# A change to a kernel

A Trainium2 kernel in raw Bass. Each change is traced through the code before it is run; then its result is given, and at the end why.

## The inputs

From the reference program:

~~~python
kernel_name = 'mk_xattn_seq_d2_seqx_r2_0ebb34'
~~~

The reference program's inputs, by name, type and shape:

~~~text
x: float32 [4, 2048, 512]
ctx_1024: float32 [4, 77, 512]
L0_xattn_Wq: float32 [512, 512]
L0_xattn_Wk: float32 [512, 512]
L0_xattn_Wv: float32 [512, 512]
L0_xattn_gamma_x: float32 [512]
L0_xattn_beta_x: float32 [512]
L0_xattn_gamma_f: float32 [512]
L0_xattn_beta_f: float32 [512]
L1_xattn_W_qkv: float32 [1536, 512]
L1_xattn_b_qkv: float32 [1536]
L1_xattn_W_o: float32 [512, 512]
L1_xattn_b_o: float32 [512]
L1_xattn_ln_gamma: float32 [512]
L1_xattn_ln_beta: float32 [512]
~~~

## The kernel

This version passes the check below. Parts that the changes do not touch are left out, as marked.

~~~python
from contextlib import ExitStack
import numpy as np
import concourse.bass as bass
from concourse import mybir
F32 = mybir.dt.float32
F32R = mybir.dt.float32r
F16 = mybir.dt.float16
ALU = mybir.AluOpType
ACT = mybir.ActivationFunctionType
AX = mybir.AxisListType
P = 128
HI, LO = 0, 1
X0, X1 = 0, 1
class Order:
    def __init__(self, in_round, where, first, steady):
        self.in_round, self.where, self.first, self.steady = in_round, where, first, steady
    def done(self, kind, t, b):
        m = b + self.where[kind, t]
        if isinstance(m, int):
            return sum(len(self.in_round(i)) for i in range(self.first, m)) + self.in_round(m).index((kind, t)) + 1
        n = len(self.in_round(2))
        before = sum(len(self.in_round(i)) for i in range(self.first, 2))
        return m * n + (before - 2 * n + self.in_round(2).index((kind, t)) + 1)
    def before(self, kind, t, b):
        n = self.done(kind, t, b) - 1
        return None if isinstance(n, int) and n == 0 else n
def build(nc, x, ctx_in, ctxT_in, wq0, wk0, wv0, gx, bx, gf, bf, w1T, bq1, bk1, bv1, woT, bo, lng, lnb, out):
    B, T, D = x.shape
    C = ctx_in.shape[1]
    H = 16
    HD = D // H
    KC = D // P
    TILES = 4
    ROWS = TILES * P
    BLOCKS = B * T // ROWS
    PER_BATCH = T // ROWS
    UNITS = 2 * TILES
    GH = P // HD
    GK = GH * C
    UK = 2 * GK
    CH = -(-UK // P)
    UP = CH * P
    VW = HD + 1
    EPS = 1e-5
    SCALE = 1.0 / float(np.sqrt(np.float32(HD)))
    BC = B * C
    spans = []
    slot = 0
    for j in range(CH):
        a, b = P * j // C, min(-(-min(P * (j + 1), UK) // C), UK // C)
        spans.append((a, b, slot))
        slot += b - a
    SLOTS = slot
    RENEWALS = GH + 1
    plan = {(0, 0): ("cT2", "wo1"), (0, 1): ("xT3", "wo2"), (0, 2): ("cT3", "qb0"), (0, 3): (None, "wo3"),
            (0, 4): (None, "qb1"), (0, 5): (None, "qb2"), (0, 6): (None, "qb3"), (0, 7): ("zT0", "zT1"),
            (1, 0): ("zT2", "zT3"), (1, 1): (None, "qa0"), (1, 2): (None, "qa1"), (1, 3): ("cT0", "qa2"),
            (1, 4): (None, "wo0"), (1, 5): ("cT1", "qa3"), (1, 6): ("xT0", "xT1"), (1, 7): ("xT2", None)}
    where = {(kind, t): {"zT": -1, "qa": -1, "xT": t // 3, "qb": 1, "cT": 1 + t // 2, "wo": 1 + (t + 2) // 3}[kind]
             for kind in ("zT", "qa", "xT", "qb", "cT", "wo") for t in range(4)}
    FIRST, STEADY = -1, BLOCKS - 2
    def exists(b):
        return not isinstance(b, int) or 0 <= b < BLOCKS
    def item_at(m, layer, u, place):
        name = plan[layer, u][place]
        if name is None:
            return None
        kind, t = name[:-1], int(name[-1])
        b = m - where[kind, t]
        return (kind, t, b) if exists(b) else None
    def items_of_round(m):
        found = [item_at(m, layer, u, place) for layer in range(2) for u in range(UNITS) for place in range(2)]
        return [i[:2] for i in found if i]
    MISC = Order(items_of_round, where, FIRST, STEADY)
    SPLIT = Order(lambda m: [i for i in items_of_round(m) if i[0] != "wo"], where, FIRST, STEADY)
    def step_before(m, layer, u):
        return (m, layer, u - 1) if u else (m, 0, UNITS - 1) if layer else (m - 1, 1, UNITS - 1)
    def in_turned(kind, t, b):
        return isinstance(b, int) and (kind, t, b) in [("qa", 1, 0), ("qa", 3, 0), ("qa", 1, 1), ("qa", 3, 1)] + [
            ("wo", 2, BLOCKS - 2), ("wo", 3, BLOCKS - 2), ("qb", 2, BLOCKS - 1), ("wo", 2, BLOCKS - 1)]
    def last_in_bank(m, layer, u):
        turned_bank = in_turned(*item_at(m, layer, u, 1))
        while not isinstance(m, int) or m >= FIRST:
            m, layer, u = step_before(m, layer, u)
            if turned_bank and unit_at(m, layer, u):
                return None, unit_at(m, layer, u)
            item = item_at(m, layer, u, 1)
            if item and in_turned(*item) == turned_bank:
                return item, None
        return None, None
    def unit(layer, b, u):
        if layer == 0:
            return u + 1 if isinstance(b, int) and b == 0 else b * (2 * UNITS) + (u + 1 - UNITS)
        return b * (2 * UNITS) + (u + 1 + (UNITS if isinstance(b, int) and b == BLOCKS - 1 else 2 * UNITS))
    def unit_at(m, layer, u):
        if u < 0:
            at = (1, m - 2, u + UNITS) if layer == 0 else (0, m, u + UNITS)
        elif u < UNITS:
            at = (layer, m - layer, u)
        else:
            at = (1, m - 1, u - UNITS) if layer == 0 else (0, m + 1, u - UNITS)
        return at if exists(at[1]) else None
    def is_int(n, top):
        return isinstance(n, int) and n <= top
    ctx = ExitStack()
    with ctx:
        def sb(name, shape, dt=F32):
            return ctx.enter_context(nc.sbuf_tensor(name, shape, dt))
        def sem(name):
            return ctx.enter_context(nc.semaphore(name))
        scores = ctx.enter_context(nc.psum_tensor("scores", [P, 2, 2, 512], F32))
        turned = ctx.enter_context(nc.psum_tensor("turned", [P, 2, 512], F32))
        heads_out = ctx.enter_context(nc.psum_tensor("heads_out", [P, 512], F32))
        misc = ctx.enter_context(nc.psum_tensor("misc", [P, 512], F32))
        ident = sb("ident", [P, P])
        ones = sb("ones", [P, P])
# ... lines 117 to 131 left out
        xT = [sb(f"xT{i}", [P, KC, ROWS], F32R) for i in range(2)]
        cT = [sb(f"cT{i}", [P, KC, ROWS], F32R) for i in range(2)]
        staging = B * 2 * H * VW
        q_all = sb("q_all", [P, 2 * KC * ROWS + max(2 * KC * ROWS, staging)], F16)
# ... lines 136 to 139 left out
        probT = [[sb(f"probT{i}{s}", [P, UP], F16) for s in range(2)] for i in range(2)]
        top = sb("top", [P, 2, 8])
        rden = sb("rden", [P, 2, 8])
        stat = sb("stat", [P, TILES, 6])
# ... lines 144 to 158 left out
        s_misc = sem("misc_made")
        s_high = sem("high_taken")
        s_low = sem("low_taken")
        s_scores = sem("scores_made")
        s_top = sem("top_found")
        s_sub = sem("top_subtracted")
# ... lines 165 to 192 left out
        s_fsplit = sem("context_split")
        s_whigh = sem("weights_high")
        s_wlow = sem("weights_low")
        s_kvmade = sem("keys_values_made")
        s_kfull = sem("keys_full")
# ... lines 198 to 208 left out
        RAW = (0, 1, 0, 1, 0, 1, 1)
        wk, wv = cT, w_o
        fT = [[w_q1[i][:, :, 0:BC] for i in range(2)], [xT[i][:, :, 0:BC] for i in range(2)]]
        craw = xin
# ... lines 213 to 220 left out
        def wview(w):
            return w.rearrange("(k p) n -> p k n", p=P)
        w1v = [w1T[:, i * D:(i + 1) * D].rearrange("(k p) n -> p k n", p=P) for i in range(3)]
        jobs = [(w1v[1], None, wk), (w1v[2], None, wv), (wview(wk0), None, wk), (wview(wv0), None, wv),
                (wview(wq0), GX, w_q0), (w1v[0], None, w_q1), (wview(woT), None, w_o)]
        LAYERS = (1, 0)
        def key_bank(g):
            return scores[:, g // 2, g % 2, :]
        def value_bank(b):
            return (turned[:, 0, :], turned[:, 1, :], heads_out[:], misc[:])[b]
        def vnow(l, i, half, s, n):
            return v_now[l][:, i, half * SLOTS + s:half * SLOTS + s + n, :]
        block = ctx.enter_context(nc.Block())
        places = []
        for j, (a, b, s) in enumerate(spans):
            for h in range(a, b):
                lo, hi = max(h * C, P * j), min((h + 1) * C, P * (j + 1))
                places.append((h, s + h - a, lo - h * C, hi - h * C, lo - P * j))
        def bank_of(kind, t, b):
            u = next((u for (_, u), (at_a, _) in plan.items() if at_a == f"{kind}{t}"), None)
            if u is not None:
                return scores[:, (u + 1) % 2, 0, :]
            return turned[:, 1, :] if in_turned(kind, t, b) else misc[:]
        @block.sync
        def _(sp):
            def raw(n):
                earlier = [i for i in range(n) if RAW[i] == RAW[n]]
                if earlier:
                    sp.wait_ge(s_wlow, earlier[-1] + 1)
                sp.dma_start(w_raw[RAW[n]][:], jobs[n][0]).then_inc(s_wraw[RAW[n]], 16)
            sp.dma_start(craw[0:C, :, :], ctx_in.rearrange("b c d -> c b d")).then_inc(s_ctx, 16)
            raw(0)
# ... lines 253 to 260 left out
            raw(3)
            def place(q):
                sp.wait_ge(s_vhigh, B * (q + 1))
                sp.wait_ge(s_vlow, B * (q + 1))
                v = v_all[LAYERS[q]][:].rearrange("p b i (half s) v -> p (b i) half s v", half=2)
                src = vst.rearrange("p i (half h) v -> p i half h v", half=2)
                for h, s, a, b, p0 in places:
                    sp.dma_start(v[p0:p0 + b - a, :, :, s, :], src[a:b, :, :, h, :]).then_inc(s_place, 16)
            sp.wait_ge(s_clear, 9)
            raw(4)
            place(0)
            raw(5)
            place(1)
            for c, src in enumerate((bo, lng, lnb)):
                sp.dma_start(rows_bc[:, c, :], src.partition_broadcast(P)).then_inc(s_rows, 16)
            def load(b, t):
                if not exists(b):
                    return
                src = x_v[b * TILES + t] if isinstance(b, int) else x_v[bass.ds(b * TILES + t, 1)].squeeze(0)
                blocks = b * 16
                sp.wait_ge(s_xin[t], blocks)
                sp.wait_ge(s_z[t], blocks)
                sp.dma_start(xnew[:, t, :], src).then_inc(s_x[t], 16)
            def keep(b, t):
                if not exists(b):
                    return
                if exists(b - 1):
                    sp.wait_ge(s_x1, (b - 1) * TILES + (t + 1))
                else:
                    sp.wait_ge(s_cz, B)
                    sp.wait_ge(s_x[t], 16)
                sp.dma_start(xin[:, t, :], xnew[:, t, :]).then_inc(s_xin[t], 16)
            def store(b, t):
                if not exists(b):
                    return
                dst = out_v[b * TILES + t] if isinstance(b, int) else out_v[bass.ds(b * TILES + t, 1)].squeeze(0)
                sp.wait_ge(s_fin, b * (2 * TILES) + 2 * (t + 1))
                sp.dma_start(dst, zc[:, t, :]).then_inc(s_stored[t], 16)
            def round_(m):
                store(m - 2, 0)
                keep(m + 1, 0)
                store(m - 2, 1)
                store(m - 2, 2)
                load(m + 2, 0)
                keep(m + 1, 1)
                store(m - 2, 3)
                load(m + 2, 1)
                keep(m + 1, 2)
                load(m + 2, 2)
                keep(m + 1, 3)
                load(m + 2, 3)
# ... lines 312 to 319 left out
            for t in range(TILES):
                sp.wait_ge(s_stored[t], 16 * BLOCKS)
        @block.gpsimd
        def _(pool):
# ... lines 324 to 331 left out
            def norm_steps(mean, var, r, sh, signal, before):
                n, w = var.shape
                pool.tensor_tensor(r, var, eps[0:n, 0:w], ALU.add).then_inc(signal, 1)
                pool.wait_ge(signal, before + 1)
                pool.tensor_tensor(r, r, minus_half[0:n, 0:w], ALU.pow).then_inc(signal, 1)
                pool.wait_ge(signal, before + 2)
                pool.tensor_tensor(sh, mean, r, ALU.mult).then_inc(signal, 1)
                pool.wait_ge(signal, before + 3)
                pool.tensor_tensor(sh, zero[0:n, 0:w], sh, ALU.subtract).then_inc(signal, 1)
# ... lines 341 to 351 left out
            def norm_columns(stats, r, sh, t, signal, before):
                norm_steps(stats[:, t, 0:1], stats[:, t, 1:2], r[:, t:t + 1], sh[:, t:t + 1], signal, before)
            def x_columns(b, t):
                if exists(b):
                    pool.wait_ge(s_stat, b * (2 * TILES) + 2 * (t + 1))
                    norm_columns(mv, rstd, shift, t, s_rs, b * (4 * TILES) + 4 * t)
            def last_columns(b, t):
                if exists(b):
                    pool.wait_ge(s_stat2, b * (2 * TILES) + 2 * (t + 1))
                    norm_columns(mv2, rstd2, shift2, t, s_rs2, b * (4 * TILES) + 4 * t)
            def add_x(b, t):
                if exists(b):
                    pool.wait_ge(s_xin[t], b * 16 + 16)
                    pool.wait_ge(s_norm, unit(0, b, 2 * t + 1))
                    pool.tensor_tensor(x1[:, t, :], x1[:, t, :], xin[:, t, :], ALU.add).then_inc(s_x1, 1)
            def bias_x1(b, t):
                if not exists(b):
                    return
                if isinstance(b, int) and b == 0:
                    pool.wait_ge(s_rows, 16 * 4)
                    pool.wait_ge(s_wlow, len(jobs))
                pool.wait_ge(s_x1, b * TILES + (t + 1))
                if exists(b - 1):
                    pool.wait_ge(s_low, MISC.done("wo", t, b - 1))
                pool.tensor_tensor(x1b[:, t, :], x1[:, t, :], rows_bc[:, 0, :], ALU.add).then_inc(s_x1b, 1)
            def finish(b, t):
                if not exists(b):
                    return
                n = b * (2 * TILES) + 2 * t
                r = zc[:, t, :]
                pool.wait_ge(s_applied, b * TILES + (t + 1))
                pool.tensor_tensor(r, r, rows_bc[:, 1, :], ALU.mult).then_inc(s_fin, 1)
                pool.wait_ge(s_fin, n + 1)
                pool.tensor_tensor(r, r, rows_bc[:, 2, :], ALU.add).then_inc(s_fin, 1)
            def round_(m):
                if is_int(m, 0):
                    for t in range(3):
                        x_columns(m + 1, t)
                bias_x1(m - 1, 1)
                bias_x1(m - 1, 2)
                last_columns(m - 2, 1)
                add_x(m, 0)
                last_columns(m - 2, 2)
                finish(m - 2, 1)
                bias_x1(m - 1, 3)
                last_columns(m - 2, 3)
                finish(m - 2, 2)
                add_x(m, 1)
                x_columns(m + 1, 3)
                finish(m - 2, 3)
                add_x(m, 2)
                add_x(m, 3)
                if not is_int(m, -1):
                    for t in range(3):
                        x_columns(m + 2, t)
                bias_x1(m, 0)
                last_columns(m - 1, 0)
                finish(m - 1, 0)
            for m in range(FIRST, 2):
                round_(m)
            with pool.Fori(2, STEADY) as m:
                round_(m)
            for m in range(STEADY, BLOCKS + 2):
                round_(m)
        def project(pe, dst, w, act, g, midway=lambda: None):
            n = 0
            for k in range(KC):
                if k == KC // 2:
                    midway()
                for a, b in ((HI, HI), (HI, LO), (LO, HI)):
                    mm = pe.matmul(dst, w[a][:, k, g * P:(g + 1) * P], act[b][:, k, :],
                                   start=(n == 0), stop=(n == 3 * KC - 1))
                    n += 1
            return mm
        @block.tensor
        def _(pe):
# ... lines 428 to 452 left out
                                           start=(n == 0), stop=(n == 3 * KC - 1))
                            n += 1
                    mm.then_inc(s_kvmade, 1)
            pe.wait_ge(s_kfull, 2 * KC)
            def query_bias(g):
                if g == 0:
                    pe.wait_ge(s_cols, 16 * 6)
                    pe.wait_ge(s_wraw[0], 16 * 3)
                for k in range(KC):
                    mm = pe.matmul(key_bank(1)[:, g:g + 1], w_raw[0][:, k, g * P:(g + 1) * P], cols[:, BX, k:k + 1],
                                   start=(k == 0), stop=(k == KC - 1))
                mm.then_inc(s_bias0, 1)
            turned_from = {"zT": zc, "xT": x1, "cT": zc}
            projections = {"qa": (w_q0, xT), "qb": (w_q1, xT)}
            def do_misc(m, layer, u, place, midway=lambda: None):
                item = item_at(m, layer, u, place)
                if item is None or item[0] in turned_from:
                    midway()
                if item is None:
                    return
                kind, t, b = item
                bank = bank_of(kind, t, b)
                if place == 1:
                    last, unit_before = last_in_bank(m, layer, u)
                    if last:
                        pe.wait_ge(s_low, MISC.done(*last))
                    elif unit_before:
                        pe.wait_ge(s_plow, 2 * unit(*unit_before))
                    elif isinstance(m, int) and m == -1:
                        pe.wait_ge(s_vfull, 2 * B)
                elif unit_at(m, layer, u + 1):
                    pe.wait_ge(s_sub, unit(*unit_at(m, layer, u + 1)))
                made_from = {("qa", 0): ("zT", 3), ("qb", 0): ("xT", 3)}
                if kind == "wo":
                    pe.wait_ge(s_low, MISC.done("cT", t, b))
                elif kind == "qa" and isinstance(b, int) and b == 0 and t == 0:
                    pe.wait_ge(s_wlow, 5)
                if (kind, t) in made_from:
                    pe.wait_ge(s_low, MISC.done(*made_from[kind, t], b))
                if kind in turned_from:
                    src = turned_from[kind]
                    if kind == "zT":
                        pe.wait_ge(s_z[t], b * 16 + 16)
                    elif kind == "xT":
                        pe.wait_ge(s_x1, b * TILES + (t + 1))
                    else:
                        pe.wait_ge(s_norm, unit(1, b, 2 * t + 1))
                    for k in range(KC):
                        mm = pe.transpose(bank[:, k * P:(k + 1) * P], src[:, t, k * P:(k + 1) * P], ident[:])
                elif kind in projections:
                    if isinstance(b, int) and b == 0 and t == 0 and kind == "qb":
                        pe.wait_ge(s_wlow, 6)
                    w, act = projections[kind]
                    mm = project(pe, bank, w, act, t, midway)
                else:
                    if isinstance(b, int) and b == 0 and t == 0:
                        pe.wait_ge(s_wlow, 7)
                    n = 0
                    for k in range(KC):
                        if k == KC // 2:
                            midway()
                        for i, j in ((HI, HI), (HI, LO), (LO, HI)):
                            mm = pe.matmul(bank, cT[i][:, k, t * P:(t + 1) * P], w_o[j][:, k, :],
                                           start=(n == 0), stop=(n == 3 * KC - 1))
                            n += 1
                mm.then_inc(s_misc, 1)
            def make_scores(layer, b, u, in_bank):
                t, half = u // 2, u % 2
                n = unit(layer, b, u)
                if u < 2:
                    pe.wait_ge(s_low, MISC.done("qb" if layer else "qa", 2 * u + 1, b))
                    if u == 0:
                        pe.wait_ge(s_kv[layer], b * RENEWALS + GH)
                if not is_int(n, 2):
                    pe.wait_ge(s_sub, n - 2)
                q = qT[layer]
                if in_bank:
                    pe.wait_ge(s_low, MISC.done(*in_bank))
                for g in range(2):
                    for r, (i, j) in enumerate(((HI, HI), (HI, LO), (LO, HI))):
                        mm = pe.matmul(scores[:, half, g, 0:GK], q[i][:, 2 * half + g, t * P:(t + 1) * P],
                                       k_now[layer][:, j, 2 * half + g, :], start=(r == 0), stop=(r == 2))
                mm.then_inc(s_scores, 1)
            def turn_prob(layer, b, u):
                n = unit(layer, b, u)
                pe.wait_ge(s_exp, n)
                if not is_int(n, 1):
                    pe.wait_ge(s_plow, 2 * n - 2)
                for c in range(CH):
                    mm = pe.transpose(turned[:, c // 3, c % 3 * P:(c % 3 + 1) * P],
                                      prob[u % 2][:, c * P:(c + 1) * P], ident[:])
                    if c in (2, CH - 1):
                        mm.then_inc(s_turned, 1)
            def weigh_values(layer, b, u):
                n = unit(layer, b, u)
                if not is_int(n, 1):
                    pe.wait_ge(s_norm, n - 1)
                if u == 0:
                    pe.wait_ge(s_kv[layer], b * RENEWALS + RENEWALS)
                half, y = u % 2, heads_out
                pt = probT
                for c, (h0, h1, s) in enumerate(spans):
                    if c in (0, 3):
                        pe.wait_ge(s_plow, 2 * n - (1 if c == 0 else 0))
                    for i, j in ((HI, HI), (HI, LO), (LO, HI)):
                        mm = pe.matmul(y[:, h0 * VW:h1 * VW], pt[i][u % 2][:, c * P:(c + 1) * P],
                                       vnow(layer, j, half, s, h1 - h0),
                                       start=(c == 0 and i == HI and j == HI),
                                       stop=(c == CH - 1 and i == LO), skip_group_check=True)
                mm.then_inc(s_pv, 1)
            def round_(m):
                for layer in range(2):
                    for u in range(UNITS):
                        now, last, after_next = (unit_at(m, layer, u + i) for i in (0, -1, 2))
                        if now:
                            turn_prob(*now)
                        if last:
                            weigh_values(*last)
                        if after_next:
                            make_scores(*after_next, item_at(*step_before(m, layer, u), 0))
                        do_misc(m, layer, u, 1, midway=lambda: do_misc(m, layer, u, 0))
                        if isinstance(m, int) and m == -1 and (layer, u) in ((0, 7), (1, 0)):
                            query_bias(2 * layer)
                            query_bias(2 * layer + 1)
            for m in range(FIRST, 2):
                round_(m)
            with pe.Fori(2, STEADY) as m:
                round_(m)
            for m in range(STEADY, BLOCKS + 2):
                round_(m)
        targets = {"zT": xT, "xT": xT, "cT": cT}
        def high_low(kind, t, b, i):
            if kind in targets:
                return targets[kind][i][:, :, t * P:(t + 1) * P], bank_of(kind, t, b).rearrange("p (k r) -> p k r", k=KC)
            return qT[0 if kind == "qa" else 1][i][:, t, :], bank_of(kind, t, b)
        bias_col = {"qa": BQ0, "qb": BQ}
        @block.scalar
        def _(act):
            def weights_high(n):
                _, scale, (high, _low) = jobs[n]
                raw = w_raw[RAW[n]]
                act.wait_ge(s_wraw[RAW[n]], 16 * RAW[:n + 1].count(RAW[n]))
                if n in (2, 3, 5, 6):
                    act.wait_ge(s_kvmade, {2: KC, 3: 2 * KC, 5: 4 * KC, 6: 4 * KC}[n])
                if scale is None:
                    act.activation(high[:], raw[:], ACT.Copy).then_inc(s_whigh, 1)
                    return
                act.wait_ge(s_cols, 16 * 6)
                for k in range(KC):
                    ins = act.activation(high[:, k, :], raw[:, k, :], ACT.Copy, scale=cols[:, scale, k:k + 1])
                ins.then_inc(s_whigh, 1)
            def key_high(q, g):
                act.wait_ge(s_kfull, KC * q + g + 1)
                act.activation(k_all[LAYERS[q]][:, :, HI, g, :], kf[g % 2].rearrange("p (b c) -> p b c", b=B),
                               ACT.Copy).then_inc(s_khigh, 1)
            def value_high(q, b):
                act.wait_ge(s_vfull, B * q + b + 1)
                if q and not b:
                    act.wait_ge(s_place, 16 * len(places))
                act.activation(vst[0:C, 2 * b + HI, :, 0:HD], vf[b % 2][0:C, :].rearrange("p (h d) -> p h d", h=H),
                               ACT.Copy).then_inc(s_vhigh, 1)
            weights_high(0)
            act.wait_ge(s_crs, 4)
            for b in range(B):
                act.activation(zc[0:C, b, :], craw[0:C, b, :], ACT.Identity, bias=shift[0:C, b:b + 1],
                               scale=rstd[0:C, b:b + 1]).then_inc(s_cz, 1)
            weights_high(1)
            for g in range(KC):
                key_high(0, g)
            weights_high(2)
            for b in range(B):
                value_high(0, b)
            weights_high(3)
            for g in range(KC):
                key_high(1, g)
            weights_high(4)
            for b in range(B):
                value_high(1, b)
            def take_high(item):
                if item is None or item[0] == "wo":
                    return
                kind, t, b = item
                act.wait_ge(s_misc, MISC.done(kind, t, b))
                if kind == "qa" and isinstance(b, int) and b == 0 and t == 0:
                    act.wait_ge(s_bq0, 1)
                dst, src = high_low(kind, t, b, HI)
                if kind in bias_col:
                    act.activation(dst, src, ACT.Identity, bias=cols[:, bias_col[kind], t:t + 1]).then_inc(s_high, 1)
                else:
                    act.activation(dst, src, ACT.Copy).then_inc(s_high, 1)
            def normalise(b, t):
                if not exists(b):
                    return
                if isinstance(b, int) and b == 0:
                    act.wait_ge(s_cturn, KC)
                elif isinstance(b, int) and b <= 2:
                    act.wait_ge(s_misc, MISC.done("zT", t, b - 1))
                else:
                    act.wait_ge(s_stored[t], 16 * (b - 2))
                act.wait_ge(s_rs, b * (4 * TILES) + 4 * (t + 1))
                act.activation(zc[:, t, :], xnew[:, t, :], ACT.Identity, bias=shift[:, t:t + 1],
                               scale=rstd[:, t:t + 1]).then_inc(s_z[t], 16)
            def apply_last(b, t):
                if not exists(b):
                    return
                act.wait_ge(s_rs2, b * (4 * TILES) + 4 * (t + 1))
                act.activation(zc[:, t, :], zc[:, t, :], ACT.Identity, bias=shift2[:, t:t + 1],
                               scale=rstd2[:, t:t + 1]).then_inc(s_applied, 1)
            def renew_kv(layer, b, part):
                if not exists(b):
                    return
                n = b // PER_BATCH
                if isinstance(b, int) and b == 0:
                    act.wait_ge(s_clear, 11)
                    act.wait_ge(s_klow, 2 * KC)
                    if part == GH:
                        act.wait_ge(s_place, 16 * len(places) * 2)
                elif part == 0:
                    act.wait_ge(s_scores, unit(layer, b - 1, UNITS - 1))
                elif part == GH:
                    act.wait_ge(s_pv, unit(layer, b - 1, UNITS - 1))
                a = k_all[layer] if part < GH else v_all[layer]
                src = a[:, n] if isinstance(n, int) else a[:, bass.ds(n, 1)].squeeze(1)
                if part < GH:
                    r = slice(part * HD, (part + 1) * HD)
                    act.activation(k_now[layer][r, :, :, part * C:(part + 1) * C], src[r], ACT.Copy)\
                       .then_inc(s_kv[layer], 1)
                else:
                    act.activation(v_now[layer][:], src, ACT.Copy).then_inc(s_kv[layer], 1)
            def exponent(layer, b, u):
                act.wait_ge(s_sub, unit(layer, b, u))
                p = prob[u % 2][:, 0:UK]
                act.activation(p, p, ACT.Exp).then_inc(s_exp, 1)
            def prob_high(layer, b, u):
                for part, (a, z) in enumerate(((0, 3 * P), (3 * P, UP))):
                    act.wait_ge(s_turned, 2 * unit(layer, b, u) - 1 + part)
                    act.activation(probT[HI][u % 2][:, a:z], turned[:, part, 0:z - a], ACT.Copy).then_inc(s_phigh, 1)
            def round_(m):
                for layer in range(2):
                    for u in range(UNITS):
                        now, ahead = (unit_at(m, layer, u + i) for i in (0, 1))
                        take_high(item_at(*step_before(m, layer, u), 1))
                        if now:
                            prob_high(*now)
                        if ahead:
                            exponent(*ahead)
                        early = (layer, u) in ((0, 7), (1, 0), (1, 6), (1, 7))
                        if early:
                            take_high(item_at(m, layer, u, 0))
                        if layer == 0 and u in (3, 4, 5):
                            apply_last(m - 2, u - 2)
                        if layer == 0 and u in (5, 6):
                            normalise(m + 1, u - 5)
                        if layer == 0 and u == 6:
                            normalise(m + 1, 2)
                        if layer == 0 and u == 7:
                            normalise(m + 1, 3)
                        if layer == 1 and u == 6:
                            apply_last(m - 1, 0)
                        if layer == 0:
                            for part in {0: (0,), 1: (1, 2), 2: (3,), 4: (4,)}.get(u, ()):
                                renew_kv(1, m - 1, part)
                        else:
                            for part in {0: (0,), 1: (1,), 2: (2, 3), 4: (4,)}.get(u, ()):
                                renew_kv(0, m + 1, part)
                        if not early:
                            take_high(item_at(m, layer, u, 0))
                        if layer == 1 and isinstance(m, int) and m == 0 and u in (0, 3):
                            weights_high(5 if u == 0 else 6)
            for m in range(FIRST, 2):
                round_(m)
            with act.Fori(2, STEADY) as m:
                round_(m)
            for m in range(STEADY, BLOCKS + 2):
                round_(m)
        @block.vector
        def _(dve):
            dve.wait_ge(s_ctx, 16)
            for b in range(B):
                dve.bn_stats(stat[0:C, b, :], craw[0:C, b, :]).then_inc(s_cstat, 1)
                dve.wait_ge(s_cstat, 2 * b + 1)
                dve.bn_aggr(mv[0:C, b, :], stat[0:C, b, :]).then_inc(s_cstat, 1)
            def split_context(q):
                high, low = fT[LAYERS[q]]
                dve.tensor_copy(high, fnT).then_inc(s_fsplit, 1)
                dve.wait_ge(s_fsplit, 2 * q + 1)
                dve.tensor_tensor(low, fnT, high.bitcast(F32), ALU.subtract).then_inc(s_fsplit, 1)
            def weights_low(n):
                _, scale, (high, low) = jobs[n]
                raw = w_raw[RAW[n]]
                dve.wait_ge(s_whigh, n + 1)
                if scale is None:
                    dve.tensor_tensor(low[:], raw[:], high[:].bitcast(F32), ALU.subtract).then_inc(s_wlow, 1)
                    return
                for k in range(KC):
                    ins = dve.scalar_tensor_tensor(low[:, k, :], raw[:, k, :], cols[:, scale, k:k + 1],
                                                   high[:, k, :].bitcast(F32), ALU.mult, ALU.subtract)
                ins.then_inc(s_wlow, 1)
            def key_full(q, g):
                n = KC * q + g + 1
                dve.wait_ge(s_kvmade, 2 * KC * q + g + 1)
                if n > 2:
                    dve.wait_ge(s_klow, n - 2)
                dve.tensor_scalar(kf[g % 2], key_bank(g)[:, 0:BC], SCALE, cols[:, BKS if LAYERS[q] else ZERO, g:g + 1],
                                  ALU.mult, ALU.add).then_inc(s_kfull, 1)
            def key_low(q, g):
                n = KC * q + g + 1
                dve.wait_ge(s_kfull, n)
                dve.wait_ge(s_khigh, n)
                k = k_all[LAYERS[q]]
                dve.tensor_tensor(k[:, :, LO, g, :], kf[g % 2].rearrange("p (b c) -> p b c", b=B), k[:, :, HI, g, :],
                                  ALU.subtract).then_inc(s_klow, 1)
            def value_full(q, b):
                n = B * q + b + 1
                dve.wait_ge(s_kvmade, 2 * KC * q + KC + b + 1)
                if n > 2:
                    dve.wait_ge(s_vlow, n - 2)
                if LAYERS[q]:
                    dve.wait_ge(s_rows, 16)
                    dve.tensor_tensor(vf[b % 2][0:C, :], value_bank(b)[0:C, :], bv_bc[0:C, :],
                                      ALU.add).then_inc(s_vfull, 1)
                else:
                    dve.tensor_copy(vf[b % 2][0:C, :], value_bank(b)[0:C, :]).then_inc(s_vfull, 1)
            def value_low(q, b):
                n = B * q + b + 1
                dve.wait_ge(s_vfull, n)
                dve.wait_ge(s_vhigh, n)
                dve.tensor_tensor(vst[0:C, 2 * b + LO, :, 0:HD], vf[b % 2][0:C, :].rearrange("p (h d) -> p h d", h=H),
                                  vst[0:C, 2 * b + HI, :, 0:HD], ALU.subtract).then_inc(s_vlow, 1)
            def split_all(q, full, low):
                full(q, 0)
                for i in range(1, 4):
                    full(q, i)
                    low(q, i - 1)
                low(q, 3)
            def x_stats(b, t):
                dve.wait_ge(s_x[t], b * 16 + 16)
                if exists(b - 1):
                    dve.wait_ge(s_z[t], b * 16)
                elif t == 0:
                    dve.wait_ge(s_cz, B)
                dve.bn_stats(stat[:, t, :], xnew[:, t, :]).then_inc(s_stat, 1)
            def x_aggr(b, t):
                dve.wait_ge(s_stat, b * (2 * TILES) + (2 * t + 1))
                dve.memset(idle_dve[:], 0.0)
                dve.bn_aggr(mv[:, t, :], stat[:, t, :]).then_inc(s_stat, 1)
            dve.wait_ge(s_ctxT, 16)
            split_context(0)
            dve.wait_ge(s_cols, 16 * 6)
            dve.tensor_scalar(cols[:, BKS, :], cols[:, BK, :], SCALE, None, ALU.mult).then_inc(s_bks, 1)
            dve.memset(cols[:, ZERO, :], 0.0).then_inc(s_bks, 1)
            dve.wait_ge(s_bks, 2)
# ... lines 805 to 823 left out
            def take_low(item):
# ... lines 825 to 827 left out
                if kind == "wo":
                    dve.wait_ge(s_misc, MISC.done(kind, t, b))
                    dve.wait_ge(s_x1b, b * TILES + (t + 1))
                    dve.tensor_tensor(zc[:, t, :], bank_of(kind, t, b), x1b[:, t, :], ALU.add).then_inc(s_low, 1)
                    return
                dve.wait_ge(s_high, SPLIT.done(kind, t, b))
                dst, src = high_low(kind, t, b, LO)
                high, _ = high_low(kind, t, b, HI)
                if kind in bias_col:
                    dve.scalar_tensor_tensor(dst, src, cols[:, bias_col[kind], t:t + 1], high, ALU.add,
                                             ALU.subtract).then_inc(s_low, 1)
                else:
                    dve.tensor_tensor(dst, src, high.bitcast(F32), ALU.subtract).then_inc(s_low, 1)
            def last_stats(b, t):
                dve.wait_ge(s_low, MISC.done("wo", t, b))
                dve.bn_stats(stat2[:, t, :], zc[:, t, :]).then_inc(s_stat2, 1)
            def last_aggr(b, t):
                dve.wait_ge(s_stat2, b * (2 * TILES) + (2 * t + 1))
                dve.memset(idle_dve[:], 0.0)
                dve.bn_aggr(mv2[:, t, :], stat2[:, t, :]).then_inc(s_stat2, 1)
            def seen_scores(u):
                return scores[:, u % 2, :, 0:GK].rearrange("p g (h c) -> p g h c", c=C), \
                    top[:, u % 2, :].rearrange("p (g h) -> p g h", g=2)
            def find_top(layer, b, u):
                s, mx = seen_scores(u)
                dve.wait_ge(s_scores, unit(layer, b, u))
                dve.tensor_reduce(mx, s, AX.X, ALU.max).then_inc(s_top, 1)
            def subtract_top(layer, b, u):
                n = unit(layer, b, u)
                s, mx = seen_scores(u)
                dve.wait_ge(s_top, n)
                if not is_int(n, 2):
                    dve.wait_ge(s_turned, 2 * n - 4)
                dve.tensor_tensor(prob[u % 2][:, 0:UK].rearrange("p (g h c) -> p g h c", g=2, c=C), s,
                                  mx.unsqueeze(3).to_broadcast([P, 2, GH, C]),
                                  ALU.subtract).then_inc(s_sub, 1)
            def prob_low(layer, b, u, part):
                a, z = ((0, 3 * P), (3 * P, UP))[part]
                dve.wait_ge(s_phigh, 2 * unit(layer, b, u) - 1 + part)
                dve.tensor_tensor(probT[LO][u % 2][:, a:z], turned[:, part, 0:z - a], probT[HI][u % 2][:, a:z],
                                  ALU.subtract).then_inc(s_plow, 1)
            y = heads_out[:, 0:8 * VW].rearrange("p (h v) -> p h v", v=VW)
            def invert(layer, b, u):
                dve.wait_ge(s_pv, unit(layer, b, u))
                dve.reciprocal(rden[:, u % 2, :], y[:, :, HD]).then_inc(s_rden, 1)
            def norm_heads(layer, b, u):
                t, half = u // 2, u % 2
                dve.wait_ge(s_rden, unit(layer, b, u))
                to = (x1, zc)[layer][:, t, half * (D // 2):(half + 1) * (D // 2)]
                if layer == 0 and exists(b - 1):
                    dve.wait_ge(s_x1b, (b - 1) * TILES + (t + 1))
                if layer == 1:
                    if exists(b + 2):
                        dve.wait_ge(s_misc, MISC.done("zT", t, b + 2))
                    else:
                        dve.wait_ge(s_stored[t], 16 * b)
                dve.tensor_tensor(to.rearrange("p (h d) -> p h d", d=HD), y[:, :, 0:HD],
                                  rden[:, u % 2, :].unsqueeze(2).to_broadcast([P, 8, HD]),
                                  ALU.mult).then_inc(s_norm, 1)
            def stats_at(m, layer, u):
                if isinstance(m, int) and m == 0 and layer == 0 and u < 3:
                    return x_stats, x_aggr, 1, u
                if layer == 0 and u in (2, 3, 4):
                    at = last_stats, last_aggr, m - 2, u - 1
                elif layer == 0 and u == 5:
                    at = x_stats, x_aggr, m + 1, 3
                elif layer == 1 and u in (1, 2, 4):
                    at = x_stats, x_aggr, m + 2, {1: 0, 2: 1, 4: 2}[u]
                elif layer == 1 and u == 5:
                    at = last_stats, last_aggr, m - 1, 0
                else:
                    return None
                if not exists(at[2]) or is_int(m, -1):
                    return None
                return at
            def round_(m):
                for layer in range(2):
                    for u in range(UNITS):
                        now, last, ahead = (unit_at(m, layer, u + i) for i in (0, -1, 1))
                        if ahead:
                            find_top(*ahead)
                        take_low(item_at(*step_before(m, layer, u), 0))
                        take_low(item_at(*step_before(m, layer, u), 1))
                        if ahead:
                            subtract_top(*ahead)
                        if now:
                            prob_low(*now, 0)
                        if last:
                            invert(*last)
                        if now:
                            prob_low(*now, 1)
                        stats = stats_at(m, layer, u)
                        if stats:
                            first_part, second_part, b, t = stats
                            first_part(b, t)
                        if last:
                            norm_heads(*last)
                        if stats:
                            second_part(b, t)
                        if isinstance(m, int) and m == -1 and layer == 1 and u == 0:
                            dve.wait_ge(s_bias0, KC)
                            dve.tensor_copy(cols[:, BQ0, :], key_bank(1)[:, 0:KC]).then_inc(s_bq0, 1)
                            dve.wait_ge(s_bq0, 1)
                        if layer == 1 and isinstance(m, int) and m == 0 and u in (0, 3):
                            weights_low(5 if u == 0 else 6)
            for m in range(FIRST, 2):
                round_(m)
            with dve.Fori(2, STEADY) as m:
                round_(m)
            for m in range(STEADY, BLOCKS + 2):
                round_(m)
_OUT = ((4, 2048, 512), "float32")
def kernel(x, ctx_1024, L0_xattn_Wq, L0_xattn_Wk, L0_xattn_Wv, L0_xattn_gamma_x, L0_xattn_beta_x,
           L0_xattn_gamma_f, L0_xattn_beta_f, L1_xattn_W_qkv, L1_xattn_b_qkv, L1_xattn_W_o, L1_xattn_b_o,
           L1_xattn_ln_gamma, L1_xattn_ln_beta):
    import concourse.bacc as bacc
    from concourse.bass_utils import run_bass_kernel_spmd
    def column(v):
        return np.ascontiguousarray(np.asarray(v).reshape(4, 128).T)
# ... lines 947 to 961 left out
    args = [nc.dram_tensor(n, a.shape, mybir.dt.from_np(a.dtype), kind="ExternalInput").ap()
            for n, a in arrays.items()]
    out = nc.dram_tensor("result", _OUT[0], F32, kind="ExternalOutput").ap()
    build(nc, *args, out)
    return run_bass_kernel_spmd(nc, [arrays], core_ids=[0]).results[0]["result"]
~~~

## The check

Each version is built for the chip and then run in the instruction-level simulator with its race detector on. The run must end, and the outputs must be finite and agree with the reference within bounds. A version can fail by a data race, a semaphore race, a deadlock, NaN or inf, wrong values, a read of memory that it has not written, or a refusal by the build. The simulator fills memory that was never written with NaN and refuses most reads of bytes that still belong to an earlier tile. The race detector takes semaphore waits and drains, with what follows from them, as order. Queue order serves between TensorE's matmuls and transposes, except in the row-tile case below; on another engine it does not order a compute instruction's write after an earlier compute instruction's read, whatever the distance. It also counts as data races, when nothing orders them, two engines on one PSUM bank and 32-partition quadrant, reads included; two matmuls from different row tiles of one tiling mode into one bank and quadrant; and two Pool instructions in which different Q7 cores both read or both write the same 16 partitions, the cores being counted from each operand's start partition. A wait on an engine's compute instruction covers its earlier compute instructions. Most reads of SBUF or PSUM bytes last written under another tensor's name are refused, padding included.

## Change 1, to the kernel above

~~~diff
--- before.py
+++ after.py
@@ -52,17 +52,27 @@
         slot += b - a
     SLOTS = slot
     RENEWALS = GH + 1
+    def is_int(n, top):
+        return isinstance(n, int) and n <= top
     plan = {(0, 0): ("cT2", "wo1"), (0, 1): ("xT3", "wo2"), (0, 2): ("cT3", "qb0"), (0, 3): (None, "wo3"),
             (0, 4): (None, "qb1"), (0, 5): (None, "qb2"), (0, 6): (None, "qb3"), (0, 7): ("zT0", "zT1"),
             (1, 0): ("zT2", "zT3"), (1, 1): (None, "qa0"), (1, 2): (None, "qa1"), (1, 3): ("cT0", "qa2"),
             (1, 4): (None, "wo0"), (1, 5): ("cT1", "qa3"), (1, 6): ("xT0", "xT1"), (1, 7): ("xT2", None)}
+    plan_0 = {(0, 2): (None, "zT0"), (0, 3): (None, "zT1"), (0, 4): (None, "zT2"), (0, 5): (None, "zT3"),
+              (0, 6): (None, "qa0"), (0, 7): (None, "qa1"), (1, 0): (None, "qa2"), (1, 1): (None, "qa3"),
+              (1, 2): ("xT0", "xT1"), (1, 3): ("xT2", None)}
+    plan_16 = {(0, 0): ("cT2", "wo1"), (0, 1): ("xT3", "cT3"), (0, 2): (None, "qb0"), (0, 3): (None, "qb1"),
+               (0, 4): (None, "qb2"), (0, 5): (None, "qb3"), (1, 0): (None, "wo2"), (1, 1): (None, "wo3"),
+               (1, 3): ("cT0", None), (1, 4): (None, "wo0"), (1, 5): ("cT1", None)}
+    def plan_of(m):
+        return plan_0 if isinstance(m, int) and m == 0 else plan_16 if isinstance(m, int) and m == BLOCKS else plan
     where = {(kind, t): {"zT": -1, "qa": -1, "xT": t // 3, "qb": 1, "cT": 1 + t // 2, "wo": 1 + (t + 2) // 3}[kind]
              for kind in ("zT", "qa", "xT", "qb", "cT", "wo") for t in range(4)}
     FIRST, STEADY = -1, BLOCKS - 2
     def exists(b):
         return not isinstance(b, int) or 0 <= b < BLOCKS
     def item_at(m, layer, u, place):
-        name = plan[layer, u][place]
+        name = plan_of(m).get((layer, u), (None, None))[place]
         if name is None:
             return None
         kind, t = name[:-1], int(name[-1])
@@ -76,8 +86,9 @@
     def step_before(m, layer, u):
         return (m, layer, u - 1) if u else (m, 0, UNITS - 1) if layer else (m - 1, 1, UNITS - 1)
     def in_turned(kind, t, b):
-        return isinstance(b, int) and (kind, t, b) in [("qa", 1, 0), ("qa", 3, 0), ("qa", 1, 1), ("qa", 3, 1)] + [
-            ("wo", 2, BLOCKS - 2), ("wo", 3, BLOCKS - 2), ("qb", 2, BLOCKS - 1), ("wo", 2, BLOCKS - 1)]
+        return isinstance(b, int) and (kind, t, b) in [
+            ("qa", 1, 0), ("qa", 3, 0), ("qa", 3, 1), ("cT", 3, BLOCKS - 2), ("qb", 1, BLOCKS - 1),
+            ("qb", 3, BLOCKS - 1), ("wo", 2, BLOCKS - 1)]
     def last_in_bank(m, layer, u):
         turned_bank = in_turned(*item_at(m, layer, u, 1))
         while not isinstance(m, int) or m >= FIRST:
@@ -100,8 +111,6 @@
         else:
             at = (1, m - 1, u - UNITS) if layer == 0 else (0, m + 1, u - UNITS)
         return at if exists(at[1]) else None
-    def is_int(n, top):
-        return isinstance(n, int) and n <= top
     ctx = ExitStack()
     with ctx:
         def sb(name, shape, dt=F32):
@@ -237,7 +246,8 @@
                 lo, hi = max(h * C, P * j), min((h + 1) * C, P * (j + 1))
                 places.append((h, s + h - a, lo - h * C, hi - h * C, lo - P * j))
         def bank_of(kind, t, b):
-            u = next((u for (_, u), (at_a, _) in plan.items() if at_a == f"{kind}{t}"), None)
+            steps = plan_of(b + where[kind, t]).items()
+            u = next((u for (_, u), (at_a, _) in steps if at_a == f"{kind}{t}"), None)
             if u is not None:
                 return scores[:, (u + 1) % 2, 0, :]
             return turned[:, 1, :] if in_turned(kind, t, b) else misc[:]
@@ -384,20 +394,27 @@
                 pool.wait_ge(s_fin, n + 1)
                 pool.tensor_tensor(r, r, rows_bc[:, 2, :], ALU.add).then_inc(s_fin, 1)
             def round_(m):
+                late = isinstance(m, int) and m == BLOCKS
                 if is_int(m, 0):
-                    for t in range(3):
+                    for t in range(TILES):
                         x_columns(m + 1, t)
                 bias_x1(m - 1, 1)
-                bias_x1(m - 1, 2)
+                if not late:
+                    bias_x1(m - 1, 2)
                 last_columns(m - 2, 1)
                 add_x(m, 0)
+                if late:
+                    finish(m - 2, 1)
+                    bias_x1(m - 1, 2)
                 last_columns(m - 2, 2)
-                finish(m - 2, 1)
+                if not late:
+                    finish(m - 2, 1)
                 bias_x1(m - 1, 3)
                 last_columns(m - 2, 3)
                 finish(m - 2, 2)
                 add_x(m, 1)
-                x_columns(m + 1, 3)
+                if not is_int(m, 0):
+                    x_columns(m + 1, 3)
                 finish(m - 2, 3)
                 add_x(m, 2)
                 add_x(m, 3)
@@ -462,6 +479,8 @@
                     mm = pe.matmul(key_bank(1)[:, g:g + 1], w_raw[0][:, k, g * P:(g + 1) * P], cols[:, BX, k:k + 1],
                                    start=(k == 0), stop=(k == KC - 1))
                 mm.then_inc(s_bias0, 1)
+            for g in range(KC):
+                query_bias(g)
             turned_from = {"zT": zc, "xT": x1, "cT": zc}
             projections = {"qa": (w_q0, xT), "qb": (w_q1, xT)}
             def do_misc(m, layer, u, place, midway=lambda: None):
@@ -571,9 +590,6 @@
                         if after_next:
                             make_scores(*after_next, item_at(*step_before(m, layer, u), 0))
                         do_misc(m, layer, u, 1, midway=lambda: do_misc(m, layer, u, 0))
-                        if isinstance(m, int) and m == -1 and (layer, u) in ((0, 7), (1, 0)):
-                            query_bias(2 * layer)
-                            query_bias(2 * layer + 1)
             for m in range(FIRST, 2):
                 round_(m)
             with pe.Fori(2, STEADY) as m:
@@ -696,17 +712,20 @@
                             prob_high(*now)
                         if ahead:
                             exponent(*ahead)
-                        early = (layer, u) in ((0, 7), (1, 0), (1, 6), (1, 7))
+                        at_b = item_at(m, layer, u, 1)
+                        early = at_b is None or at_b[0] in targets
                         if early:
                             take_high(item_at(m, layer, u, 0))
-                        if layer == 0 and u in (3, 4, 5):
+                        if isinstance(m, int) and m == BLOCKS and (layer, u) in ((0, 3), (1, 2), (1, 3)):
+                            apply_last(m - 2, 1 if layer == 0 else u)
+                        elif layer == 0 and u in (3, 4, 5) and not (isinstance(m, int) and m == BLOCKS):
                             apply_last(m - 2, u - 2)
-                        if layer == 0 and u in (5, 6):
-                            normalise(m + 1, u - 5)
-                        if layer == 0 and u == 6:
-                            normalise(m + 1, 2)
-                        if layer == 0 and u == 7:
-                            normalise(m + 1, 3)
+                        if isinstance(m, int) and m == 0:
+                            if layer == 0 and 1 <= u < 1 + TILES:
+                                normalise(1, u - 1)
+                        elif layer == 0 and u >= 5:
+                            for t in {5: (0,), 6: (1, 2), 7: (3,)}[u]:
+                                normalise(m + 1, t)
                         if layer == 1 and u == 6:
                             apply_last(m - 1, 0)
                         if layer == 0:
@@ -717,8 +736,8 @@
                                 renew_kv(0, m + 1, part)
                         if not early:
                             take_high(item_at(m, layer, u, 0))
-                        if layer == 1 and isinstance(m, int) and m == 0 and u in (0, 3):
-                            weights_high(5 if u == 0 else 6)
+                        if layer == 1 and isinstance(m, int) and m == 0 and u in (1, 4):
+                            weights_high(5 if u == 1 else 6)
             for m in range(FIRST, 2):
                 round_(m)
             with act.Fori(2, STEADY) as m:
@@ -885,8 +904,12 @@
                                   rden[:, u % 2, :].unsqueeze(2).to_broadcast([P, 8, HD]),
                                   ALU.mult).then_inc(s_norm, 1)
             def stats_at(m, layer, u):
-                if isinstance(m, int) and m == 0 and layer == 0 and u < 3:
-                    return x_stats, x_aggr, 1, u
+                if isinstance(m, int) and m == 0 and layer == 0:
+                    return (x_stats, x_aggr, 1, u) if u < TILES else None
+                if isinstance(m, int) and m == BLOCKS and layer == 0 and u > 2:
+                    return None
+                if isinstance(m, int) and m == BLOCKS and layer == 1 and u in (1, 2):
+                    return last_stats, last_aggr, m - 2, u + 1
                 if layer == 0 and u in (2, 3, 4):
                     at = last_stats, last_aggr, m - 2, u - 1
                 elif layer == 0 and u == 5:
@@ -928,8 +951,8 @@
                             dve.wait_ge(s_bias0, KC)
                             dve.tensor_copy(cols[:, BQ0, :], key_bank(1)[:, 0:KC]).then_inc(s_bq0, 1)
                             dve.wait_ge(s_bq0, 1)
-                        if layer == 1 and isinstance(m, int) and m == 0 and u in (0, 3):
-                            weights_low(5 if u == 0 else 6)
+                        if layer == 1 and isinstance(m, int) and m == 0 and u in (1, 4):
+                            weights_low(5 if u == 1 else 6)
             for m in range(FIRST, 2):
                 round_(m)
             with dve.Fori(2, STEADY) as m:
~~~

### Trace

1. The hunks in order.
 - `is_int` moves up; no effect on its own.
 - `plan_0`, `plan_16`, `plan_of`: new item schedules for rounds m=0 and m=BLOCKS (16, since B*T/ROWS = 4*2048/512). They touch the `misc`, `turned` and `scores` banks and the counts on `s_misc`, `s_low`, `s_high`.
 - `in_turned`: a new list of items placed in `turned[:, 1, :]`.
 - `bank_of`: uses the plan of the item's round.
 - Pool `round_`: order in rounds 0, -1 and 16.
 - PE: `query_bias` moves in front of the rounds (bank `key_bank(1)` = `scores[:, 0, 1, :]`, semaphore `s_bias0`).
 - ACT: `early`, `apply_last`, `normalise`, `weights_high(5/6)` positions.
 - DVE: `stats_at` and `weights_low` positions.

2. Counts. Round -1 uses `plan` with b = m - where >= 0: zT and qa (where -1) give b=0, and xT0..2 need b=-1, so they are absent. Round -1 holds zT0..3 and qa0..3, 8 items. In round 0, `plan_0` holds zT0..3 (b=1), qa0..3 (b=1) and xT0..2 (b=0): 11 items. The old round 0 held the same 11: xT3 has where 1, qb 1, cT 1 or 2, wo 1 or 2. None is lost. Round 16 under `plan`: zT/qa b=17 are absent, xT0..2 b=16 absent, xT3 b=15, qb b=15, cT0,1 b=15, cT2,3 b=14, wo0 b=15, wo1..3 (where 2) b=14. That is 1+4+4+4 = 13. `plan_16`: cT2, wo1, xT3, cT3, qb0..3, wo2, wo3, cT0, wo0, cT1 = 13. It is complete. `Order.done` for symbolic m sums rounds -1, 0, 1 by length, unchanged: 8+11+len(1). For integers it sums `in_round(i)`, which follows the new plans. Its index order is layer, u, place 0 then place 1.

3. Does PE issue order match that order? `do_misc(..., 1, midway=...)` runs place 0 in the midway. For a transpose or None at place 1, `midway()` runs first; for a projection or `wo`, place 0 runs at k=KC//2 and its `s_misc` increment precedes place 1's. In `plan_16` (0,1), `("xT3","cT3")`: cT3 is in `turned_from`, so xT3 runs first. For (1,3) `("cT0", None)`: item None calls midway. The counts hold.

4. `last_in_bank` calls `in_turned(*item_at(m, layer, u, 1))`, which needs an item. It is called only after `item is None: return`, at place 1. Inside its loop `item_at` uses the earlier round's plan. For symbolic m the loop walks back with `m - 1` symbolic, `plan_of` giving `plan`; m=16 is not symbolic there, since the Fori range is 2..STEADY=14. At m=2 the walk reaches round 1, which uses `plan`. The first place-1 item in (0,0) has predecessor (1,6) xT1 of the former round, and round 1 is normal. At m=17: `plan` (0,0) has cT2 b=15, wo1 b=15, xT3 b=16 absent, wo2, cT3, wo3 b=15. The walk from wo1 reaches round 16's wo0 at (1,4): right by `plan_of(16)`.

5. Place-1 items in `turned[:, 1, :]`. Unit transposes write chunks c=3.. into `turned[:, 1]`, so such an item must lie where no unit's `turn_prob` is live. With `turned_bank`, the walk returns the nearest earlier unit, unless a turned item comes first, and waits `s_plow >= 2*unit`; the next `turn_prob` waits `s_exp >= n` and, past the first unit, `s_plow >= 2n-2`. Which items have a later unit?
 Units: layer 0 of b runs in round b, layer 1 of b in round b+1. Round 0 has layer 0 of b=0 at (0,u), and (1,u) has layer 1 of b=-1, absent. Round 16 has (0,u) layer 0 of b=16, absent, and (1,u) layer 1 of b=15.
 ("qa",1,0) and ("qa",3,0) in round -1 at (1,1) and (1,5): no units precede. ("qa",3,1) in round 0 at (1,1): layer 0 finished at (0,7). ("cT",3,14) at round 16 (0,1). ("qb",1,15) at (0,3), ("qb",3,15) at (0,5). ("wo",2,15) at round 17 (0,1). Each lies in a unit-free stretch.

6. Next turned use after each. After qa3,1 at round 0 (1,1), the next `turn_prob` is round 1 (0,0), unit(0,1,0). PE writes `turned[:,1]` there. Does it wait on the take of qa3? It is covered through `make_scores(0,1,u=1)`, which waits `s_low >= done("qa",3,1)` and is issued earlier as `after_next` at (1,7). Covered. After qb3,15: layer 1 units of 15 start at (1,0) and `make_scores` u=1 at (0,7) waits on qb3. Covered; qb1 and cT3 come before it in `s_low`. Also `last_in_bank` for qb3 at (0,5): the walk from (0,4) finds qb2 (not turned), then (0,3) qb1, turned, with `unit_at(16,0,*)` None. It waits `s_low` of qb1. For cT3 at (0,1): from (0,0), `unit_at(16,0,0)` = layer 0 of 16, None; its item wo1 is not turned; then (15,1,7): unit layer 1 of b=14 exists, wait `s_plow >= 2*unit`. Good. The same-bank reader on ACT/DVE closes with the `s_plow` wait, since DVE's `prob_low` follows ACT's `prob_high`.

7. The misc-bank items. Round 0: zT0 at (0,2) is the first; the walk passes (0,1), (0,0) with no item, then round -1: (1,7) item None at place 1, (1,6) xT1 absent, (1,5) qa3,0 turned, (1,4) wo0 absent, (1,3) qa2,0: waits its `s_low`. Consecutive zT0..3 each wait the former. Alternation is not needed for correctness.

8. Place-0 items use `scores[:, (u+1)%2, 0, :]`. Round 0: xT0 at (1,2) and xT2 at (1,3): bank halves 1 and 0. The wait is `elif unit_at(m, layer, u+1)`: for (0,1,3) layer 1 of b=-1 is absent, so no wait. What used those banks before? The scores of layer 0 b=0 units 6 and 7, finished by `s_sub`. PE orders them: `turn_prob(0,0,7)` at (0,7) waits `s_exp` for unit 8, and ACT's exponent waits `s_sub`. DVE's read is over. xT0 to half 1 and xT2 to half 0 are both safe.
 The later `make_scores(0,1,u=0)` at (1,6) receives `item_at(step_before)` = (1,5), None under `plan_0`; u=1 at (1,7) gets (1,6), None. Half 0 bank 0 was last used by xT2, read by ACT and DVE. What orders it? `make_scores` u=0 waits `s_low >= MISC.done("qa",1,1)`, which lies before xT; `s_kv[0] >= b*RENEWALS+GH`; and `s_sub >= n-2`, n=unit(0,1,0)=16+1-8=9, so 7. None covers xT2. 9. Could another wait between (1,3) and (1,6) on PE close step 8? At m=0, steps (1,4) and (1,5) have `unit_at(0,1,4..7)` = layer 1 of b=-1, None, so there is no `turn_prob`, `weigh_values` or `make_scores`. `plan_0` has no items there. The `in_bank` value naming xT2 would arrive at step (1,4), but `after_next` is None there, so `if after_next:` drops it. The same happens to xT0 at step (1,3).
 The `s_kv[0]` wait at (1,6): GH=4 and RENEWALS=5, so it asks 1*5+4 = 9. ACT posts increment 9 in `renew_kv(0, 1, 3)` at (1,2), before its `take_high` of xT2 at (1,3). xT2's transposes wait for `s_x1 >= 3`, which concerns `x1`, not readers of the bank.

10. The accesses concerned: `make_scores(0,1,0)` writes `scores[:, 0, 0, 0:GK]`. The earlier reads are ACT's Copy and DVE's `dve.tensor_tensor(dst, src, high.bitcast(F32), ALU.subtract)`, both from `bank_of("xT",2,0)` = `scores[:, 0, 0, :]`. The bytes overlap and no wait chain leads from those reads to the write. The Trainium skill's PSUM page says to guard PSUM by bank and quadrant, and that hardware does not arbitrate. Half 1 has a partial counterpart: xT0's ACT read precedes `s_kv` count 9, but DVE's low read at step (1,3) is covered neither by that nor by the `qa3` wait at (1,7).

11. Does round 16 have the same gap? cT2 (0,0) and xT3 (0,1) precede qb1 at (0,3), and `make_scores(1,15,0)` at (0,6) waits `s_low >= done("qb",1,15)`, later in the count. It is closed. cT0 at (1,3) has `after_next` at (1,4), where `in_bank` is cT0. Closed. cT1 at (1,5) is followed at (1,6) by `unit_at(16,1,8)` = layer 0 of 17, None, so nothing writes scores there.

12. `query_bias` early: PE first waits `s_kfull >= 2*KC`, so `key_bank(1)` has been read. DVE copies it at (1,0) of round -1, and its later `take_low` of qa1 precedes the `s_low` wait of `make_scores(0,0,0)`. Closed.

13. Deadlock checks. Round 0: pool takes all four `x_columns(1,t)` first; DVE offers them at u=0..3 with no dependence on `add_x(0,*)`, since `norm_heads` of b=0 has no `s_x1b` wait. ACT's `normalise(1,t)` at u=1..4 follows. Round 16: wo2 and wo3 at (1,0) and (1,1) reach DVE at (1,1) and (1,2), `stats_at` is placed there, ACT applies at (1,2) and (1,3), and layer 1 `norm_heads` for t=2 first needs `s_stored[2]` at (1,5). No cycle appears. The opening of `take_low` is left out; its printed part shows the read and the `s_high` wait.

14. Weighing: counts, the turned bank, `query_bias` and round 16 close. The scores bank between round 0's xT2 (and xT0) and the first scores of block 1 is unordered on every schedule. The values would probably be right in time, but a detector that follows waits would report it. A data race is the forecast.

Verdict before the run: it fails with a data race (chance of passing: 12 in 100).

### Result

The version failed with a data race.

~~~text
PsumBankConflict: PSUM bank conflict (core 0): PE WRITE(scores) and the earlier Activation READ(scores) both use PSUM bank 0, partitions 0-31, and nothing orders them: the earlier instruction is Activation instruction #89 and engine PE is only synchronized with Activation instructions through #87.
Prior Instruction I-5497 : ACT Activation wait:S[misc_made]>=19 out=[dt.float32r@xT0_set+256:[[2048, 128], [512, 4], [1, 128]]] in=[dt.float32@scores_set:[[2048, 128], [1, 512]], 0, 1, 0] func=ActivationFunctionType.Copy  update:S[high_taken]++1
Current Instruction I-1698 :  PE Matmult wait:S[top_subtracted]>=7 out=[dt.float32@scores_set:[[2048, 128], [1, 308]]] in=[dt.float16@k_now0_set:[[2464, 128], [1, 308]], dt.float16@q_all_set:[[8320, 128], [1, 128]]] start_tensor_calc=True stop_tensor_calc=False tile_size=(128, 128) tile_position=(0, 0) 
~~~

## Trying a fix

Steps 8 to 10: `misc_made>=19` is xT2 of block 0 (8 + 11); `top_subtracted>=7` is `make_scores(0, 1, 0)`, behind ACT #87, not #89. Step 11 misses a sibling: round 16's xT3 now runs before `cT3`'s waits, unordered after xT2's readers in `scores[:, 0, 0, :]`.

~~~diff
--- before.py
+++ after.py
@@ -502,4 +502,6 @@
                 elif unit_at(m, layer, u + 1):
                     pe.wait_ge(s_sub, unit(*unit_at(m, layer, u + 1)))
+                elif (kind, t) == ("xT", 3):
+                    pe.wait_ge(s_low, MISC.done("xT", 2, b))
                 made_from = {("qa", 0): ("zT", 3), ("qb", 0): ("xT", 3)}
                 if kind == "wo":
@@ -545,4 +547,6 @@
                 if not is_int(n, 2):
                     pe.wait_ge(s_sub, n - 2)
+                if layer == 0 and is_int(b, 1) and b == 1 and u == 0:
+                    pe.wait_ge(s_low, MISC.done("xT", 2, 0))
                 q = qT[layer]
                 if in_bank:
~~~

DVE's low read of xT2 waits for ACT's high read, so `s_low` at 19 orders both readers, and xT0's, before block 1's scores. The `elif` wait does the same for block 15's xT3. DVE takes both items before anything that needs the waiting PE work, so no cycle appears. The remaining risk is a further fault in the rearranged rounds 0 and 16, or in lines left out. Chance of passing: 85 in 100.

The patched version passed the check.

The run confirms that the patched version passes; it was not run on a chip. The patch cures the reported pair, and the same wait covers xT0, since `s_low` counts it earlier. The `elif` orders block 15's xT3 after xT2, but no run tested that hunk alone, so it is not proven. What is given up is PE's freedom to start these writes before DVE's low reads end.

## Why change 1 failed

The deciding rule, stated by the message and the Trainium skill's PSUM page, is that two engines on one bank and quadrant must be ordered.

In the passing kernel xT2 stood at (1, 7), and the scores issued in the next step received it as `in_bank`. Round 16's xT3 ran in the midway of wo2, whose wait `pe.wait_ge(s_low, MISC.done("cT", t, b))` for cT2 came first; cT2 comes after xT2 in `s_low`, so that wait covered both reads of xT2.

A chip would be exposed: PE has only the waits traced above between xT2's transposes and these matmuls, so a collision or an overwritten xT2 is likely (not run).

The trace in hindsight. Steps 8 to 10 decided it; the message settles the pair, n=9 and the 7.
- Step 5: "in round -1 at (1,1) and (1,5)" is false for qa1. `plan` puts it at (1, 2).
- Step 11: its answer holds for the items and scores it names, but round 16 is not closed, so step 14's "round 16 close" is false. xT2 of block 15 at round 15 (1, 7) and xT3 at round 16 (0, 1) share a bank. No unit gives a wait, and the preceding wo1 waits for xT1, which comes before xT2. The patched version's `elif` makes xT3 wait for xT2 there.
- Step 14: "The values would probably be right in time" is a guess against the code. PE has no work between xT2's transposes and the scores.

Step 10's DVE doubt for xT0 stands in the code; the patched version waits for that read through xT2's later count.

Step 13 leaned on the printed part of `take_low`.

To carry over. When a schedule moves items that share a PSUM bank with later writes, recheck guards that look back a fixed number of steps: find the bank's last readers before each write, in special first and last rounds too, including one moved item overwriting another.
